# A change to a kernel

A Trainium2 kernel in raw Bass. Each change is traced through the code before it is run; then its result is given, and at the end why.

## The inputs

From the reference program:

~~~python
kernel_name = 'mk_decoder_postln_d1_seqx_r8_c02a98'
~~~

The reference program's inputs, by name, type and shape:

~~~text
x: float32 [16, 128, 256]
ctx_2048: float32 [16, 128, 256]
mask_SxS2_bc0: bool [128, 128]
mask_BxS2_bk0: bool [16, 128]
L0_attn_wq_a: float32 [256, 192]
L0_attn_q_a_ln_w: float32 [192]
L0_attn_wq_b: float32 [192, 3072]
L0_attn_wkv_a: float32 [256, 128]
L0_attn_kv_a_ln_w: float32 [64]
L0_attn_wkv_b: float32 [64, 4096]
L0_attn_wo: float32 [2048, 256]
L0_xattn_Wq: float32 [256, 256]
L0_xattn_bq: float32 [256]
L0_xattn_Wk: float32 [64, 256]
L0_xattn_bk: float32 [64]
L0_xattn_Wv: float32 [64, 256]
L0_xattn_bv: float32 [64]
L0_xattn_Wo: float32 [256, 256]
L0_xattn_bo: float32 [256]
L0_ffn_w_router: float32 [256, 8]
L0_ffn_w_fc: float32 [8, 256, 256]
L0_ffn_w_proj: float32 [8, 256, 256]
~~~

## The kernel

This version passes the check below. Parts that the changes do not touch are left out, as marked.

~~~python
from contextlib import ExitStack
import numpy as np
import concourse.bass as bass
from concourse import mybir
F32 = mybir.dt.float32
F32R = mybir.dt.float32r
BF16 = mybir.dt.bfloat16
U8 = mybir.dt.uint8
U32 = mybir.dt.uint32
ALU = mybir.AluOpType
ACT = mybir.ActivationFunctionType
AX = mybir.AxisListType
B, S, D = 16, 128, 256
KT_D = D // 128
H, QL, KL, DR, DN, DV = 16, 192, 64, 64, 128, 128
QB = QL - 128
HC = 4
NCA = H // HC
XH, G, HD = 32, 8, 8
NCX = XH // HC
HALF = G // 2
SLOT = HALF * HD
E, TOPK = 8, 2
TC = 4
NCH = B // TC
NPX = 4
BIG = 1e30
MLA_SCALE = float((DN + DR) ** -0.5)
XAT_SCALE = float(HD ** -0.5)
RMS_EPS, LN_EPS = 1e-6, 1e-5
def decoder_layer(nc, io):
    with ExitStack() as ctx:
        def sb(name, shape, dt=F32):
            return ctx.enter_context(nc.sbuf_tensor(name, shape, dt))
        def ps(name):
            return ctx.enter_context(nc.psum_tensor(name, [128, 512], F32))
        def sem(name):
            return ctx.enter_context(nc.semaphore(name))
        def f32(t):
            return t.bitcast(F32)
        x2_hbm = nc.dram_tensor("x2_hbm", (B, S, D), F32).ap()
# ... lines 42 to 54 left out
        with nc.sbuf_tensor("stage1", [128, 4096], F32) as stage1:
# ... lines 56 to 62 left out
        with nc.sbuf_tensor("WQh", [128, 2, H, 128], F32R) as WQh:
# ... lines 64 to 68 left out
        VO = sb("VO", [128, H // 2, D])
# ... lines 70 to 96 left out
        KT = sb("KT", [128, 128])
# ... lines 98 to 100 left out
        QT = sb("QT", [128, HC * 128])
# ... lines 102 to 122 left out
        QX = sb("QX", [128, NCX, 128], F32R)
        KX = sb("KX", [128, 2, HALF, 128], F32R)
# ... lines 125 to 141 left out
        def loaded(name, shape, dt=F32):
            return setup_only.enter_context(nc.sbuf_tensor(name, shape, dt))
# ... lines 144 to 195 left out
        a_aT = sem("a_aT")
# ... lines 197 to 203 left out
        p_s = sem("p_s")
# ... lines 205 to 266 left out
        def there(i):
            return not isinstance(i, int) or 0 <= i < B
        def have(eng, s, i, per, k):
            if there(i):
                eng.wait_ge(s, i * per + k)
        def freed(eng, s, i, per, k):
            have(eng, s, i - 1, per, k)
        def mla_chunk(j, c):
            return j + c // NCA, c % NCA
        def xat_chunk(x, c):
            return x + c // NCX, c % NCX
        def pipeline(eng, step):
            for j in range(-1, LOOP_FROM):
                step(j)
            with eng.Fori(LOOP_FROM, B - 2) as j:
                step(j)
            for j in range(B - 2, B + 3):
                step(j)
        def phase_b_begins(j, n):
            return isinstance(j, int) and (j, n) == (B, 0)
        def early_expert(j, n):
            e = (j - B) * NCA + n - 1 if isinstance(j, int) else -1
            return [e] if 0 <= e < E else []
        def first(c):
            return isinstance(c, int) and c == 0
        def final(c):
            return isinstance(c, int) and c == NCH - 1
        def prepare_at(c):
            return E - 1 if first(c) else E - 3
        def route_at(c):
            return E - 1 if first(c) else E - 2
        def chunks(eng, expert):
            with eng.Fori(1, NCH - 1) as c:
                for e in range(E):
                    expert(c, e)
            for e in range(E):
                expert(NCH - 1, e)
        def earlier(eng, s, c, per, k):
            if not first(c) or k > 0:
                eng.wait_ge(s, c * per + k)
        LOOP_FROM = 4
        N_CONST, N_LO = 12, 4
        F_V, F_LN, F_AC = 13, 3 * TC, TC * E
        n_setup = 18
        SETUP = 16 * n_setup
# ... lines 312 to 314 left out
            def bc(ap, n):
                return ap.partition_broadcast(128)
# ... lines 317 to 330 left out
            def load_xT(i):
                freed(sp, a_xs, i, 2, 2)
                sp.dma_start(xT[:], io["xT"][:, :, bass.ds(i * S, S)]).then_inc(d_x, 16)
            def load_x_res(i):
                freed(sp, v_l1, i, 3, 1)
                sp.dma_start(x_res[:], io["x"][i]).then_inc(d_xr, 16)
            def load_ctx(i):
                freed(sp, b_xs, i, 2, 1)
                freed(sp, w_xs, i, 2, 1)
                sp.dma_start(ctxT[:], io["ctxT"][:, :, bass.ds(i * S, S)]).then_inc(d_c, 16)
            def load_pad(i):
                freed(sp, w_cm, i, 1, 1)
                sp.dma_start(pad8[:], io["padmask"][i].partition_broadcast(128)).then_inc(d_p, 16)
            def store_x2(i):
                have(sp, w_x2, i, 1, 1)
                sp.dma_start(x2_hbm[i], x2[:]).then_inc(d_x2, 16)
            def step(j):
                if phase_b_begins(j, 0): load_chunk(0)
                if isinstance(j, int) and j == B + 1: load_chunk(1)
                if there(j + 2): load_xT(j + 2)
                if there(j): load_x_res(j)
                if there(j - 3): store_x2(j - 3)
                if there(j): load_ctx(j)
                if there(j): load_pad(j)
                if isinstance(j, int) and j == -1:
                    sp.wait_ge(s_p, 2 * NCA)
                    sp.dma_start(wfc, io["wfc"]).then_inc(wf_ld, 16)
                    sp.dma_start(wpj, io["wpj"]).then_inc(wf_ld, 16)
            def load_chunk(c):
                if not first(c):
                    sp.wait_ge(f_ac, c * F_AC + (TC - F_AC))
                sp.wait_ge(d_x2, 16 * min(B, TC * (c + 1)) if isinstance(c, int) else 16 * B)
                sp.dma_start(x2c[:], x2_hbm[bass.ds(c * TC, TC)].rearrange("t p d -> p t d")).then_inc(f_ld, 16)
            def store_chunk(c):
                sp.wait_ge(f_ln, c * F_LN + F_LN)
                sp.dma_start(io["out"][bass.ds(c * TC, TC)].rearrange("t p d -> p t d"), y3[:]).then_inc(f_st, 16)
# ... lines 367 to 375 left out
        def _(pe):
# ... lines 377 to 398 left out
            def split_matmul(out, terms):
                for k, (w, m) in enumerate(terms):
                    last = pe.matmul(out, w, m, start=(k == 0), stop=(k == len(terms) - 1))
                return last
# ... lines 403 to 409 left out
            def mla_latents_T(i):
                have(pe, g_qk, i, 3, 3)
                have(pe, v_qk, i, 5, 5)
                freed(pe, v_qT, i, NCA, NCA)
                pe.transpose(qb[:, 0:128], qn[:, 0:128], ident[:])
                pe.transpose(qb[:, 128:256], qn[:, 128:256], ident[:])
                pe.transpose(qb[:, 256:384], kvn[:], ident[:]).then_inc(p_aT, 1)
            def mla_query(i, n):
                if n == 0:
                    have(pe, a_aT, i, 3, 3)
                    have(pe, v_aT, i, 1, 1)
                else:
                    have(pe, v_qT, i, NCA, n)
                hs = slice(HC * n, HC * n + HC)
                split_matmul(qb[:], [(qAh[:], WQh[:, 0, hs, :]), (qAh[:], WQl[:, 0, hs, :]), (qAl[:], WQh[:, 0, hs, :]),
                                     (qBs[:], WQh[:, 1, hs, :]), (qBs[:], WQl[:, 1, hs, :])]).then_inc(p_q, 1)
            def mla_query_T(i, n):
                have(pe, g_rp, i, 2 * NCA, 2 * n + 2)
                for j in range(HC):
                    last = pe.transpose(qb[:, j * 128:(j + 1) * 128], Qs[:, j, :], ident[:])
                last.then_inc(p_qT, 1)
            def mla_scores(i, n):
                have(pe, v_qT, i, NCA, n + 1)
                if n >= 2:
                    have(pe, a_pT, i, NCA, n - 1)
                else:
                    freed(pe, a_pT, i, NCA, n + 3)
                bank = sa[n % 2]
                for j in range(HC):
                    last = pe.matmul(bank[:, j * 128:(j + 1) * 128], QT[:, j * 128:(j + 1) * 128], KT[:],
                                     start=True, stop=True)
                last.then_inc(p_s, 1)
            def mla_probs_T(i, n):
                have(pe, a_ex, i, NCA, n + 1)
                for j in range(HC):
                    last = pe.transpose(sa[n % 2][:, j * 128:(j + 1) * 128], Pa[:, n % 2, j * 128:(j + 1) * 128], ident[:])
                last.then_inc(p_pT, 1)
            def mla_values(i, n):
                have(pe, a_pT, i, NCA, n + 1)
                if n == 0:
                    have(pe, g_kv, i, 1, 1)
                    freed(pe, v_l1, i, 3, 1)
                elif n == 1:
                    have(pe, a_oT, i, NCA, n)
                    have(pe, v_qk, i + 1, 5, 5)
                else:
                    have(pe, a_oT, i, NCA, n)
                for j in range(HC):
                    last = pe.matmul(ob[:, j * 65:(j + 1) * 65], PTa[:, n % 2, j * 128:(j + 1) * 128], kv[:],
                                     start=True, stop=True)
                last.then_inc(p_pv, 1)
            def mla_out_T(i, n):
                have(pe, v_o, i, NCA, n + 1)
                for k in range(2):
                    last = pe.transpose(ob[:, k * 128:(k + 1) * 128],
                                        Oa[:, 2 * k:2 * k + 2, :].rearrange("p h c -> p (h c)"), ident[:])
                last.then_inc(p_oT, 1)
            def mla_project(i):
                have(pe, a_oT, i, NCA, NCA)
                split_matmul(ob[:, 0:D], [(OTa[:, k, :], VO[:, k, :]) for k in range(H // 2)]).then_inc(p_y, 1)
            def xat_x_T(i):
                have(pe, v_x1, i, 1, 1)
                have(pe, w_l2, i - 2, 3, 1)
                for k in range(KT_D):
                    last = pe.transpose(mb[:, k * 128:(k + 1) * 128], x1[:, k * 128:(k + 1) * 128], ident[:])
                last.then_inc(q_xT, 1)
            def xat_qkv(i):
# ... lines 477 to 484 left out
                last.then_inc(q_qkv, 1)
            def xat_keys_T(i):
                have(pe, b_ar, i, 2, 2)
                have(pe, g_ar, i, 2, 1)
                for k in range(2):
                    last = pe.transpose(mb[:, k * 128:(k + 1) * 128],
                                        karr[:, k].rearrange("p a b c -> p (a b c)"), ident[:])
                last.then_inc(q_kT, 1)
            def xat_queries_T(i, half):
                have(pe, g_ar, i, 2, 2)
                if half == 0:
                    have(pe, w_kx, i, 2, 2)
                else:
                    have(pe, b_qx, i, 2, 1)
                for r in range(HC):
                    last = pe.transpose(mb[:, r * 128:(r + 1) * 128],
                                        qarr[:, half * HC + r].rearrange("p a b -> p (a b)"), ident[:])
                last.then_inc(q_qx, 1)
            def xat_scores(i, n):
                if n == 0:
                    have(pe, w_kx, i, 2, 2)
                    freed(pe, w_ms, i, NCX, NCX)
                else:
                    have(pe, w_ms, i, NCX, n)
                if n % HC == 0:
                    have(pe, b_qx, i, 2, n // HC + 1)
                pe.matmul(sx[0][:], QX[:, n, :], KX[:, n // HC].rearrange("p g s -> p (g s)"), start=True, stop=True)\
                  .then_inc(q_s, 1)
            def xat_probs_T(i, n):
                have(pe, b_ex, i, NCX, n + 1)
                if n == 0:
                    freed(pe, b_pT, i, NCX, NCX)
                else:
                    have(pe, b_pT, i, NCX, n)
                for j in range(HC):
                    last = pe.transpose(sx[1][:, j * 128:(j + 1) * 128], Px[:, n % NPX, j * 128:(j + 1) * 128], ident[:])
                last.then_inc(q_pT, 1)
            def xat_values(i, n):
                have(pe, b_pT, i, NCX, n + 1)
                if n == 0:
                    have(pe, g_vx, i, 1, 1)
                    freed(pe, w_o, i, 3, 3)
                for j in range(HC):
                    c = (n * HC + j) * (HD + 1)
                    last = pe.matmul(xo[:, c:c + HD + 1], PTx[:, n % 2, j * 128:(j + 1) * 128],
                                     vx[:, (n // HC) * HALF + j, :], start=True, stop=True)
                last.then_inc(q_pv, 1)
            def xat_out_T(i):
                have(pe, w_o, i, 3, 3)
                have(pe, b_qx, i + 1, 2, 2)
                for k in range(KT_D):
                    last = pe.transpose(mb[:, k * 128:(k + 1) * 128],
                                        Ox[:, k * 16:(k + 1) * 16, :].rearrange("p h c -> p (h c)"), ident[:])
                last.then_inc(q_oT, 1)
            def xat_project(i):
                have(pe, b_oT, i, 1, 1)
                have(pe, w_oT, i, 1, 1)
                terms = []
                for k in range(KT_D):
                    terms += [(OTxh[:, k, :], xwh[:, k, 384:640]), (OTxh[:, k, :], xwl[:, k, 384:640]),
                              (OTxl[:, k, :], xwh[:, k, 384:640])]
                split_matmul(mb[:, 0:D], terms).then_inc(q_y, 1)
            def piece(x, c):
                if c + 3 != NCX and there(xat_chunk(x, c + 3)[0]): xat_scores(*xat_chunk(x, c + 3))
                if there(xat_chunk(x, c + 1)[0]): xat_probs_T(*xat_chunk(x, c + 1))
                if there(x): xat_values(x, c)
            def step(j):
                for n in range(NCA):
                    if phase_b_begins(j, n): prepare_T(0)
                    if n == NCA - 1 and there(j - 1): xat_scores(j - 1, 0)
                    if there(mla_chunk(j, n + 1)[0]): mla_scores(*mla_chunk(j, n + 1))
                    if n == 0 and there(j - 1): mla_project(j - 1)
                    if n == 2 and there(j + 1): mla_latents_T(j + 1)
                    piece(j - 2, 2 * n)
                    if n == 0 and there(j - 3): xat_out_T(j - 3)
                    if n == 1 and there(j - 1): xat_x_T(j - 1)
                    if n == 3 and there(j - 1): xat_queries_T(j - 1, 1)
                    if there(mla_chunk(j, n + 2)[0]): mla_query(*mla_chunk(j, n + 2))
                    if n == 2 and there(j - 1): xat_keys_T(j - 1)
                    if there(j): mla_values(j, n)
                    piece(j - 2, 2 * n + 1)
                    if n == 0 and there(j - 3): xat_project(j - 3)
                    if n == 1 and there(j - 1): xat_qkv(j - 1)
                    if there(j): mla_out_T(j, n)
                    if there(mla_chunk(j, n + 2)[0]): mla_query_T(*mla_chunk(j, n + 2))
                    if there(mla_chunk(j, n + 1)[0]): mla_probs_T(*mla_chunk(j, n + 1))
                    if n == 0 and there(j + 1): mla_latents(j + 1)
                    if n == 2 and there(j - 1): xat_queries_T(j - 1, 0)
                    if phase_b_begins(j, n): route(0)
                    for e in early_expert(j, n): expert(0, e)
            def prepare_T(c):
                pe.wait_ge(f_ld, c * 16 + 16)
                if isinstance(c, int) and c == 0:
                    pe.wait_ge(a_pT, B * NCA)
                    pe.wait_ge(wf_ok, 2)
                elif isinstance(c, int) and c == 1:
                    pe.wait_ge(b_pT, B * NCX)
                for k in range(KT_D):
                    bank = (sa if isinstance(c, int) and c == 0 else sx)[k]
                    for t in range(TC):
                        last = pe.transpose(bank[:, t * 128:(t + 1) * 128], x2c[:, t, k * 128:(k + 1) * 128], ident[:])
                    last.then_inc(f_T, 1)
            def route(c):
                pe.wait_ge(f_ev, c * KT_D + KT_D)
                if isinstance(c, int) and c == 0:
                    pe.wait_ge(v_qT, B * NCA)
                elif isinstance(c, int) and c == 1:
                    pe.wait_ge(w_l2, B * 3)
                bank = qb if isinstance(c, int) and c == 0 else mb
                for t in range(TC):
                    last = split_matmul(bank[:, t * E:(t + 1) * E],
                                        [(x2T[:, k, t * 128:(t + 1) * 128], wr[:, k, :]) for k in range(KT_D)])
                last.then_inc(f_lg, 1)
            def hidden(c, e):
                if e == 0:
                    pe.wait_ge(f_lo, c * KT_D + KT_D)
                for m in range(2):
                    earlier(pe, f_r, c, 2 * E, 2 * (e - 1) + m + 1)
                    terms = []
                    for k in range(KT_D):
                        w = slice(m * 128, (m + 1) * 128)
                        terms += [(wfch[:, k, e, w], x2Th[:, k, :]), (wfcl[:, k, e, w], x2Th[:, k, :]),
                                  (wfch[:, k, e, w], x2Tl[:, k, :])]
                    split_matmul(sa[m][:], terms).then_inc(f_h, 1)
            def project(c, e):
                if isinstance(c, int) and (c, e) == (0, 0):
                    pe.wait_ge(f_v, 1)
                    pe.wait_ge(v_l1, B * 3)
                pe.wait_ge(f_sq, c * (2 * E) + (2 * e + 2))
                for q in range(2):
                    earlier(pe, f_ac, c, F_AC, (e - 1) * TC + 2 * q + 2)
                    for u in range(2):
                        t = 2 * q + u
                        last = split_matmul((qb, ob)[q][:, u * D:(u + 1) * D],
                                            [(h2[:, e % 2, k, t * 128:(t + 1) * 128], wpj[:, e, k, :]) for k in range(KT_D)])
                    last.then_inc(f_y, 1)
            def expert(c, e):
                if e == 0:
                    if not first(c): project(c - 1, E - 1)
                    hidden(c, 0)
                else:
                    hidden(c, e)
# ... lines 627 to 633 left out
        def _(act):
# ... lines 635 to 650 left out
            def mla_split(i):
                have(act, d_x, i, 16, 16)
                freed(act, p_a, i, 1, 1)
                act.activation(xTh[:], xT[:], ACT.Copy).then_inc(a_xs, 1)
            def mla_squares(i):
                have(act, p_a, i, 1, 1)
                freed(act, g_rs, i, 2, 2)
                act.activation(sqj[:], ob[:, 0:QL], ACT.Square, scale=float(QL ** -0.5), accum_out=ms[:, 0:1]).then_inc(a_sq, 1)
                act.wait_ge(a_sq, i * 2 + 1)
                act.activation(sqj[:, 0:KL], ob[:, QL:QL + KL], ACT.Square, scale=float(KL ** -0.5),
                               accum_out=ms[:, 1:2]).then_inc(a_sq, 1)
            def mla_latents_take(i):
                have(act, p_aT, i, 1, 1)
                act.activation(qAh[:], qb[:, 0:128], ACT.Copy).then_inc(a_aT, 1)
                act.activation(qBs[:], qb[:, 128:256], ACT.Copy).then_inc(a_aT, 1)
                act.activation(KT[:], qb[:, 256:384], ACT.Copy).then_inc(a_aT, 1)
            def mla_query_take(i, n):
                have(act, p_q, i, NCA, n + 1)
                act.activation(Qs[:].rearrange("p h c -> p (h c)"), qb[:], ACT.Copy).then_inc(a_q, 1)
            def mla_exp(i, n):
                have(act, g_sub, i, NCA, n + 1)
                act.activation(Pa[:, n % 2, :], Pa[:, n % 2, :], ACT.Exp, scale=MLA_SCALE).then_inc(a_ex, 1)
            def mla_probs_take(i, n):
                have(act, p_pT, i, NCA, n + 1)
                if n >= 2:
                    have(act, p_pv, i, NCA, n - 1)
                else:
                    freed(act, p_pv, i, NCA, n + 3)
                act.activation(PTa[:, n % 2, :], sa[n % 2][:], ACT.Copy).then_inc(a_pT, 1)
            def mla_out_take(i, n):
                have(act, p_oT, i, NCA, n + 1)
                act.activation(OTa[:, 2 * n:2 * n + 2, :].rearrange("p k t -> p (k t)"), ob[:, 0:256], ACT.Copy)\
                   .then_inc(a_oT, 1)
            def xat_split_ctx(i):
                have(act, d_c, i, 16, 16)
                freed(act, q_qkv, i, 1, 1)
                act.activation(xch[:, 2:4, :], ctxT[:], ACT.Copy).then_inc(b_xs, 1)
            def xat_split_x(i):
                have(act, q_xT, i, 1, 1)
                act.activation(xch[:, 0:2, :].rearrange("p k t -> p (k t)"), mb[:, 0:256], ACT.Copy).then_inc(b_xs, 1)
            def xat_arrange_hi(i):
                have(act, w_qkv, i, 1, 1)
                freed(act, q_qx, i, 2, 2)
                act.activation(qarr[:, :, 0:2, :].bitcast(F32R),
                               qkv[:, 0:256].rearrange("p (n c) -> p n c", n=NCX).unsqueeze(2).to_broadcast([128, NCX, 2, SLOT]),
                               ACT.Copy).then_inc(b_ar, 1)
                act.activation(karr[:, :, :, 0, :].bitcast(F32R),
                               qkv[:, 256:320].rearrange("p (n c) -> p n c", n=2).unsqueeze(2).to_broadcast([128, 2, 2, SLOT]),
                               ACT.Copy).then_inc(b_ar, 1)
            def xat_queries_take(i, half):
                have(act, q_qx, i, 2, half + 1)
                freed(act, q_s, i, NCX, (half + 1) * HC)
                act.activation(QX[:, half * HC:(half + 1) * HC, :].rearrange("p n t -> p (n t)"), mb[:], ACT.Copy)\
                   .then_inc(b_qx, 1)
            def xat_exp(i, n):
                have(act, h_sub, i, NCX, n + 1)
                act.activation(Px[:, n % NPX, :], Px[:, n % NPX, :], ACT.Exp, scale=XAT_SCALE).then_inc(b_ex, 1)
            def xat_probs_take(i, n):
                have(act, q_pT, i, NCX, n + 1)
                if n >= 2:
                    have(act, q_pv, i, NCX, n - 1)
                else:
                    freed(act, q_pv, i, NCX, n + NCX - 1)
                act.activation(PTx[:, n % 2, :], sx[1][:], ACT.Copy).then_inc(b_pT, 1)
            def xat_out_take(i):
                have(act, q_oT, i, 1, 1)
                act.activation(OTxh[:].rearrange("p k t -> p (k t)"), mb[:, 0:256], ACT.Copy).then_inc(b_oT, 1)
            def step(j):
                for n in range(NCA):
                    if phase_b_begins(j, n): prepare_T(0)
                    if n == 2 and there(j + 1): mla_latents_take(j + 1)
                    if there(xat_chunk(j - 2, 2 * n + 1)[0]): xat_probs_take(*xat_chunk(j - 2, 2 * n + 1))
                    if there(xat_chunk(j - 2, 2 * n + 2)[0]): xat_exp(*xat_chunk(j - 2, 2 * n + 2))
                    if n == 0 and there(j - 3): xat_out_take(j - 3)
                    if n == 1 and there(j - 1): xat_split_x(j - 1)
                    if n == 3 and there(j - 1): xat_queries_take(j - 1, 1)
                    if there(mla_chunk(j, n + 2)[0]): mla_query_take(*mla_chunk(j, n + 2))
                    if there(mla_chunk(j, n + 1)[0]): mla_exp(*mla_chunk(j, n + 1))
                    if there(xat_chunk(j - 2, 2 * n + 2)[0]): xat_probs_take(*xat_chunk(j - 2, 2 * n + 2))
                    if there(xat_chunk(j - 2, 2 * n + 3)[0]): xat_exp(*xat_chunk(j - 2, 2 * n + 3))
                    if there(j): mla_out_take(j, n)
                    if n == 1 and there(j - 1): xat_arrange_hi(j - 1)
                    if there(mla_chunk(j, n + 1)[0]): mla_probs_take(*mla_chunk(j, n + 1))
                    if n == 0 and there(j + 1): mla_squares(j + 1)
                    if n == 2 and there(j - 1): xat_queries_take(j - 1, 0)
                    if n == 3 and there(j): xat_split_ctx(j)
                    if n == 3 and there(j + 2): mla_split(j + 2)
                    if phase_b_begins(j, n): route(0)
                    for e in early_expert(j, n): expert(0, e)
            def prepare_T(c):
                for k in range(KT_D):
                    act.wait_ge(f_T, c * KT_D + (k + 1))
                    if k == 0 and not first(c):
                        act.wait_ge(f_lo, c * KT_D)
                    bank = (sa if isinstance(c, int) and c == 0 else sx)[k]
                    act.activation(x2T[:, k, :], bank[:], ACT.Copy).then_inc(f_ev, 1)
            def route(c):
                act.wait_ge(f_v, c * F_V + 3)
                act.activation(p2e[:], dd[:], ACT.Exp).then_inc(f_p2, 1)
            def split(c):
                act.wait_ge(f_ev, c * KT_D + KT_D)
                if not first(c):
                    act.wait_ge(f_h, c * (2 * E))
                for k in range(KT_D):
                    act.activation(x2Th[:, k, :], x2T[:, k, :], ACT.Copy).then_inc(f_hi, 1)
            def expert(c, e):
                if e == 0: split(c)
                for m in range(2):
                    act.wait_ge(f_h, c * (2 * E) + (2 * e + m + 1))
                    earlier(act, f_sq, c, 2 * E, 2 * (e - 1) + m + 1)
                    act.activation(hr[:, m, :], sa[m][:], ACT.Relu).then_inc(f_r, 1)
                if e == prepare_at(c) and not final(c): prepare_T(c + 1)
                if e == E - 1 and not final(c): route(c + 1)
            mla_split(0)
            pipeline(act, step)
            chunks(act, expert)
        @block.vector
        def _(dve):
            dve.memset(mhalf[:], -0.5).then_inc(c_ok, 1)
            dve.memset(zero[:], 0.0).then_inc(c_ok, 1)
            dve.memset(rms_eps[:], RMS_EPS).then_inc(c_ok, 1)
            dve.memset(ln_eps[:], LN_EPS).then_inc(c_ok, 1)
            dve.memset(kv[:, KL:KL + 1], 1.0).then_inc(c_ok, 1)
            dve.memset(vx[:, :, HD:HD + 1], 1.0).then_inc(c_ok, 1)
            dve.wait_ge(d_ld, SETUP)
            dve.tensor_tensor(stage3[:, 0:2048].rearrange("p (h c) -> p h c", c=KL),
                              stage3[:, 0:2048].rearrange("p (h c) -> p h c", c=KL),
                              kvln[:].unsqueeze(1).to_broadcast([128, 2 * H, KL]), ALU.mult).then_inc(c_ok, 1)
            dve.wait_ge(c_ok, N_CONST)
            dve.tensor_tensor(wal[:], wa[:], f32(wah[:]), ALU.subtract).then_inc(c_lo, 1)
            dve.tensor_tensor(xwl[:], xw[:], f32(xwh[:]), ALU.subtract).then_inc(c_lo, 1)
            for k in range(2):
                dve.scalar_tensor_tensor(WQl[:, k, :, 0:DR], wpe[:, k], qln[:, k:k + 1], f32(WQh[:, k, :, 0:DR]),
                                         ALU.mult, ALU.subtract).then_inc(c_lo, 1)
            for n in range(NCA):
                hs = slice(HC * n, HC * n + HC)
                for k in range(2):
# ... lines 788 to 792 left out
            def mla_split(i):
                have(dve, a_xs, i, 2, 1)
                dve.tensor_tensor(xTl[:], xT[:], f32(xTh[:]), ALU.subtract).then_inc(a_xs, 1)
            def mla_normalise(i):
                have(dve, g_rs, i, 2, 2)
                freed(dve, p_aT, i, 1, 1)
                freed(dve, g_qk, i, 3, 3)
                freed(dve, g_kv, i, 1, 1)
                dve.tensor_scalar(qraw[:], ob[:, 128:QL], rstd[:, 0:1], None, ALU.mult).then_inc(v_qk, 1)
                dve.tensor_tensor(kc[:], ob[:, 256:320], cosine[:], ALU.mult).then_inc(v_qk, 1)
                dve.tensor_tensor(ks[:].rearrange("p (a c) -> p a c", a=2),
                                  ob[:, 256:320].rearrange("p (a c) -> p a c", a=2)[:, ::-1, :],
                                  sine[:].rearrange("p (a c) -> p a c", a=2), ALU.mult).then_inc(v_qk, 1)
                dve.tensor_scalar(qn[:, 0:128], ob[:, 0:128], rstd[:, 0:1], None, ALU.mult).then_inc(v_qk, 1)
                dve.tensor_scalar(kvn[:, 64:128], ob[:, QL:QL + KL], rstd[:, 1:2], None, ALU.mult).then_inc(v_qk, 1)
            def mla_latents_lo(i):
                have(dve, a_aT, i, 3, 3)
                dve.tensor_tensor(qAl[:], qb[:, 0:128], f32(qAh[:]), ALU.subtract).then_inc(v_aT, 1)
            def mla_rotate_sine(i, n):
                have(dve, a_q, i, NCA, n + 1)
                if n > 0:
                    have(dve, g_rp, i, 2 * NCA, 2 * n)
                else:
                    freed(dve, g_rp, i, 2 * NCA, 2 * NCA)
                dve.tensor_tensor(rsin[:].rearrange("p h (a c) -> p h a c", a=2),
                                  Qs[:, :, 0:DR].rearrange("p h (a c) -> p h a c", a=2)[:, :, ::-1, :],
                                  sine[:].rearrange("p (a c) -> p a c", a=2).unsqueeze(1).to_broadcast([128, HC, 2, DR // 2]),
                                  ALU.mult).then_inc(v_rp, 1)
            def mla_query_T_take(i, n):
# ... lines 822 to 826 left out
                dve.tensor_copy(QT[:], qb[:]).then_inc(v_qT, 1)
            def mla_max(i, n):
                have(dve, p_s, i, NCA, n + 1)
                masked = Pa[:, n % 2, :].rearrange("p (h s) -> p h s", h=HC)
                dve.tensor_tensor(masked, sa[n % 2][:].rearrange("p (h s) -> p h s", h=HC),
                                  causal[:].unsqueeze(1).to_broadcast([128, HC, 128]), ALU.add).then_inc(v_ms, 1)
                if n > 0:
                    have(dve, g_sub, i, NCA, n)
                else:
                    freed(dve, g_sub, i, NCA, NCA)
                have(dve, v_ms, i, NCA, n + 1)
                dve.tensor_reduce(mxa[:], masked, AX.X, ALU.max).then_inc(v_mx, 1)
            def mla_out_norm(i, n):
                have(dve, p_pv, i, NCA, n + 1)
                if n > 0:
                    have(dve, v_o, i, NCA, n)
                else:
                    freed(dve, v_o, i, NCA, NCA)
                o = ob[:, 0:HC * 65].rearrange("p (h c) -> p h c", h=HC)
                dve.reciprocal(rec[:].unsqueeze(2), o[:, :, KL:KL + 1]).then_inc(v_rc, 1)
                have(dve, v_rc, i, NCA, n + 1)
                dve.tensor_tensor(Oa[:], o[:, :, 0:KL], rec[:].unsqueeze(2).to_broadcast([128, HC, KL]), ALU.mult)\
                   .then_inc(v_o, 1)
            def mla_norm_stats(i):
                have(dve, p_y, i, 1, 1)
                have(dve, d_xr, i, 16, 16)
                freed(dve, v_x1, i, 1, 1)
                dve.tensor_tensor(r1[:], x_res[:], ob[:, 0:D], ALU.add).then_inc(v_l1, 1)
                have(dve, v_l1, i, 3, 1)
                dve.bn_stats(st1[:], r1[:]).then_inc(v_l1, 1)
                have(dve, v_l1, i, 3, 2)
                freed(dve, g_l1, i, 2, 2)
                dve.tensor_copy(carry[:], st1[:, 0:1])
                dve.bn_aggr(mv1[:], st1[:]).then_inc(v_l1, 1)
            def mla_norm(i):
                have(dve, g_l1, i, 2, 2)
                freed(dve, q_xT, i, 1, 1)
                freed(dve, g_x1, i, 1, 1)
                dve.tensor_scalar(x1[:], r1[:], mv1[:, 0:1], rs1[:], ALU.subtract, ALU.mult).then_inc(v_x1, 1)
            def xat_split_ctx(i):
                have(dve, b_xs, i, 2, 1)
                dve.tensor_tensor(xcl[:, 2:4, :], ctxT[:], f32(xch[:, 2:4, :]), ALU.subtract).then_inc(w_xs, 1)
            def xat_split_x(i):
                have(dve, b_xs, i, 2, 2)
                dve.tensor_tensor(xcl[:, 0:2, :].rearrange("p k t -> p (k t)"), mb[:, 0:256],
                                  f32(xch[:, 0:2, :].rearrange("p k t -> p (k t)")), ALU.subtract).then_inc(w_xs, 1)
            def xat_bias(i):
                have(dve, q_qkv, i, 1, 1)
                freed(dve, b_ar, i, 2, 2)
                freed(dve, g_ar, i, 2, 2)
                freed(dve, g_vx, i, 1, 1)
                dve.tensor_tensor(qkv[:], mb[:, 0:384], bqkv[:], ALU.add).then_inc(w_qkv, 1)
            def xat_mask(i):
                have(dve, d_p, i, 16, 16)
                freed(dve, q_s, i, NCX, NCX)
                dve.scalar_tensor_tensor(comb[:], pad8[:], -BIG, ssmask[:], ALU.mult, ALU.add).then_inc(w_cm, 1)
            def xat_keys(i, half):
                have(dve, q_kT, i, 1, 1)
                freed(dve, q_s, i, NCX, (half + 1) * HC)
                dve.tensor_tensor(KX[:, half], mb[:, half * 128:(half + 1) * 128].unsqueeze(1).to_broadcast([128, HALF, 128]),
                                  groupsel[:].unsqueeze(2).to_broadcast([128, HALF, 128]), ALU.mult).then_inc(w_kx, 1)
            def xat_max(i, n):
                have(dve, q_s, i, NCX, n + 1)
                if n == 0:
                    have(dve, w_cm, i, 1, 1)
                if n == NCX - 1:
                    freed(dve, w_o, i, 3, 1)
                masked = Px[:, n % NPX, :].rearrange("p (h s) -> p h s", h=HC)
                dve.tensor_tensor(masked, sx[0][:].rearrange("p (h s) -> p h s", h=HC),
                                  comb[:].unsqueeze(1).to_broadcast([128, HC, 128]), ALU.add).then_inc(w_ms, 1)
                have(dve, w_ms, i, NCX, n + 1)
                dve.tensor_reduce(mxx[:, n, :], masked, AX.X, ALU.max).then_inc(w_mx, 1)
            def xat_out_norm(i):
                have(dve, q_pv, i, NCX, NCX)
                o = xo[:, 0:XH * (HD + 1)].rearrange("p (h c) -> p h c", h=XH)
                dve.scalar_tensor_tensor(den[:].unsqueeze(2), mxx[:, NCX - 1, 0:1].unsqueeze(1).to_broadcast([128, XH, 1]), -BIG / 2,
                                         o[:, :, HD:HD + 1], ALU.is_gt, ALU.mult).then_inc(w_o, 1)
                have(dve, w_o, i, 3, 1)
                dve.reciprocal(recx[:], den[:]).then_inc(w_o, 1)
                have(dve, w_o, i, 3, 2)
                freed(dve, q_oT, i, 1, 1)
                dve.tensor_tensor(Ox[:], o[:, :, 0:HD], recx[:].unsqueeze(2).to_broadcast([128, XH, HD]), ALU.mult)\
                   .then_inc(w_o, 1)
            def xat_out_lo(i):
                have(dve, b_oT, i, 1, 1)
                dve.tensor_tensor(OTxl[:].rearrange("p k t -> p (k t)"), mb[:, 0:256],
                                  f32(OTxh[:].rearrange("p k t -> p (k t)")), ALU.subtract).then_inc(w_oT, 1)
            def xat_norm_stats(i):
                have(dve, q_y, i, 1, 1)
                have(dve, g_xb, i, 1, 1)
                freed(dve, w_x2, i, 1, 1)
                dve.tensor_tensor(r2[:], x1b[:], mb[:, 0:D], ALU.add).then_inc(w_l2, 1)
                have(dve, w_l2, i, 3, 1)
                dve.bn_stats(st2[:], r2[:]).then_inc(w_l2, 1)
                have(dve, w_l2, i, 3, 2)
                freed(dve, g_l2, i, 2, 2)
                dve.tensor_copy(carry[:], st2[:, 0:1])
                dve.bn_aggr(mv2[:], st2[:]).then_inc(w_l2, 1)
            def xat_norm(i):
                have(dve, g_l2, i, 2, 2)
                freed(dve, d_x2, i, 16, 16)
                dve.tensor_scalar(x2[:], r2[:], mv2[:, 0:1], rs2[:], ALU.subtract, ALU.mult).then_inc(w_x2, 1)
            def step(j):
                for n in range(NCA):
                    if n == NCA - 1 and there(j - 1): xat_max(j - 1, 0)
                    if there(mla_chunk(j, n + 1)[0]): mla_max(*mla_chunk(j, n + 1))
                    if n == 0 and there(j - 1): mla_norm_stats(j - 1)
                    if n == 1 and there(j + 1): mla_normalise(j + 1)
                    if n == 1 and there(j - 3): xat_norm(j - 3)
                    if n == 2 and there(j + 1): mla_latents_lo(j + 1)
                    if there(xat_chunk(j - 2, 2 * n + 3)[0]): xat_max(*xat_chunk(j - 2, 2 * n + 3))
                    if n == 0 and there(j - 1): mla_norm(j - 1)
                    if n == 0 and there(j - 3): xat_out_lo(j - 3)
                    if n == 1 and there(j - 1): xat_split_x(j - 1)
                    if there(mla_chunk(j, n + 2)[0]): mla_rotate_sine(*mla_chunk(j, n + 2))
                    if n == 2 and there(j - 1):
                        xat_keys(j - 1, 0)
                        xat_keys(j - 1, 1)
                    if there(j): mla_out_norm(j, n)
                    if 2 * n + 4 != NCX and there(xat_chunk(j - 2, 2 * n + 4)[0]): xat_max(*xat_chunk(j - 2, 2 * n + 4))
                    if n == 0 and there(j - 3): xat_norm_stats(j - 3)
                    if n == 1 and there(j - 1): xat_bias(j - 1)
                    if n == 2 and there(j - 1):
                        xat_mask(j - 1)
                    if n == 3 and there(j - 2): xat_out_norm(j - 2)
                    if there(mla_chunk(j, n + 2)[0]): mla_query_T_take(*mla_chunk(j, n + 2))
                    if n == 3 and there(j): xat_split_ctx(j)
                    if n == 3 and there(j + 2): mla_split(j + 2)
                    if phase_b_begins(j, n):
                        route(0)
                        route_weights(0)
                    for e in early_expert(j, n): expert(0, e)
            def after(c, k):
                dve.wait_ge(f_v, c * F_V + k)
            def split(c):
                for k in range(KT_D):
                    dve.wait_ge(f_hi, c * KT_D + (k + 1))
                    dve.tensor_tensor(x2Tl[:, k, :], x2T[:, k, :], f32(x2Th[:, k, :]), ALU.subtract).then_inc(f_lo, 1)
            def route(c):
                dve.wait_ge(f_lg, c + 1)
                bank = qb if isinstance(c, int) and c == 0 else mb
                dve.tensor_copy(lg[:].rearrange("p t e -> p (t e)"), bank[:, 0:TC * E]).then_inc(f_v, 1)
                after(c, 1)
                dve.tensor_copy(carry[:], lg[:, 0, 0:1])
                for t in range(TC):
                    last = dve.max(top[:, t, :], lg[:, t, :])
                last.then_inc(f_v, 1)
                after(c, 2)
                dve.tensor_tensor(dd[:].unsqueeze(2), top[:, :, 1:2], top[:, :, 0:1], ALU.subtract).then_inc(f_v, 1)
                for t in range(TC):
                    last = dve.max_index(topi[:, t, :], top[:, t, :], lg[:, t, :])
                last.then_inc(f_v, 1)
            def route_weights(c):
                after(c, 4)
                dve.tensor_copy(topf[:], topi[:, :, 0:2]).then_inc(f_v, 1)
                dve.wait_ge(f_p2, c + 1)
                dve.tensor_scalar(p2d[:], p2e[:], 1.0, None, ALU.add).then_inc(f_v, 1)
                after(c, 6)
                dve.reciprocal(pr[:, :, 0:1].rearrange("p t a -> p (t a)"), p2d[:]).then_inc(f_v, 1)
                after(c, 7)
                dve.tensor_tensor(pr[:, :, 1:2].rearrange("p t a -> p (t a)"), p2e[:],
                                  pr[:, :, 0:1].rearrange("p t a -> p (t a)"), ALU.mult).then_inc(f_v, 1)
                after(c, 8)
                for oh, a in ((oh1, 0), (oh2, 1)):
                    dve.tensor_tensor(oh[:], eidx[:].unsqueeze(1).to_broadcast([128, TC, E]),
                                      topf[:, :, a:a + 1].to_broadcast([128, TC, E]), ALU.is_equal).then_inc(f_v, 1)
                after(c, 10)
                for oh, a in ((oh1, 0), (oh2, 1)):
                    dve.tensor_tensor(oh[:], oh[:], pr[:, :, a:a + 1].to_broadcast([128, TC, E]), ALU.mult).then_inc(f_v, 1)
            def route_sum(c):
                after(c, 12)
                dve.tensor_tensor(wt[:], oh1[:], oh2[:], ALU.add).then_inc(f_v, 1)
                after(c, 13)
            def accumulate(c, e):
                for t in range(TC):
                    if t % 2 == 0:
                        dve.wait_ge(f_y, c * (2 * E) + (2 * e + t // 2 + 1))
                    if e > 0:
                        dve.wait_ge(f_ac, c * F_AC + ((e - 1) * TC + t + 1))
                    dve.scalar_tensor_tensor(acc[:, t, :], (qb, ob)[t // 2][:, (t % 2) * D:(t % 2 + 1) * D],
                                             wt[:, t, e:e + 1], (x2c if e == 0 else acc)[:, t, :], ALU.mult, ALU.add)\
                       .then_inc(f_ac, 1)
# ... lines 1009 to 1043 left out
        def _(gp):
            gp.wait_ge(c_ok, N_CONST)
            def power(dst, var, tmp, eps, s, i, per=2):
                gp.tensor_tensor(tmp, var, eps.to_broadcast(list(tmp.shape)), ALU.add).then_inc(s, 1)
                gp.wait_ge(s, i * per + 1)
                gp.tensor_tensor(dst, tmp, mhalf[:, 0:1].to_broadcast(list(tmp.shape)), ALU.pow).then_inc(s, 1)
            def mla_rstd(i):
                have(gp, a_sq, i, 2, 2)
                freed(gp, v_qk, i, 5, 5)
                power(rstd[:], ms[:], mse[:], rms_eps[:], g_rs, i)
            def mla_rest(i):
                have(gp, v_qk, i, 5, 3)
                freed(gp, p_aT, i, 1, 1)
                gp.tensor_tensor(kvn[:, 0:64], kc[:], ks[:], ALU.add).then_inc(g_qk, 1)
                gp.tensor_copy(qn[:, 128:192].bitcast(F32R), qraw[:]).then_inc(g_qk, 1)
                have(gp, g_qk, i, 3, 2)
                gp.tensor_tensor(qn[:, 192:256], qraw[:], qn[:, 128:192], ALU.subtract).then_inc(g_qk, 1)
            def mla_keep_values(i):
                have(gp, v_qk, i, 5, 5)
                freed(gp, p_pv, i, NCA, NCA)
                gp.tensor_tensor(kv[:, 0:KL], kvn[:, 64:128], zero[:].to_broadcast([128, KL]), ALU.add).then_inc(g_kv, 1)
            def mla_rotate(i, n):
                have(gp, a_q, i, NCA, n + 1)
                gp.tensor_tensor(rcos[:], Qs[:, :, 0:DR], cosine[:].unsqueeze(1).to_broadcast([128, HC, DR]), ALU.mult)\
                  .then_inc(g_rp, 1)
                have(gp, g_rp, i, 2 * NCA, 2 * n + 1)
                have(gp, v_rp, i, NCA, n + 1)
                gp.tensor_tensor(Qs[:, :, 0:DR], rcos[:], rsin[:], ALU.add).then_inc(g_rp, 1)
            def mla_less_max(i, n):
                have(gp, v_mx, i, NCA, n + 1)
                scores = Pa[:, n % 2, :].rearrange("p (h s) -> p h s", h=HC)
                gp.tensor_tensor(scores, scores, mxa[:].unsqueeze(2).to_broadcast([128, HC, 128]), ALU.subtract)\
                  .then_inc(g_sub, 1)
            def xat_less_max(i, n):
                have(gp, w_mx, i, NCX, n + 1)
                scores = Px[:, n % NPX, :].rearrange("p (h s) -> p h s", h=HC)
                gp.tensor_tensor(scores, scores, mxx[:, n, :].unsqueeze(2).to_broadcast([128, HC, 128]), ALU.subtract)\
                  .then_inc(h_sub, 1)
            def mla_norm(i):
                have(gp, v_l1, i, 3, 3)
                freed(gp, v_x1, i, 1, 1)
                power(rs1[:], mv1[:, 1:2], ve1[:], ln_eps[:], g_l1, i)
            def xat_keep(i):
                have(gp, v_x1, i, 1, 1)
                freed(gp, g_xb, i, 1, 1)
                gp.tensor_tensor(x1k[:], x1[:], zero[:].to_broadcast([128, D]), ALU.add).then_inc(g_x1, 1)
            def xat_keep_biased(i):
                have(gp, g_x1, i, 1, 1)
                freed(gp, w_l2, i, 3, 1)
                gp.tensor_tensor(x1b[:], x1k[:], bo[:], ALU.add).then_inc(g_xb, 1)
            def xat_arrange_lo(i):
                have(gp, b_ar, i, 2, 2)
                gp.tensor_tensor(karr[:, :, :, 1, :],
                                 qkv[:, 256:320].rearrange("p (n c) -> p n c", n=2).unsqueeze(2).to_broadcast([128, 2, 2, SLOT]),
                                 karr[:, :, :, 0, :], ALU.subtract).then_inc(g_ar, 1)
                gp.tensor_tensor(qarr[:, :, 2:4, :],
                                 qkv[:, 0:256].rearrange("p (n c) -> p n c", n=NCX).unsqueeze(2).to_broadcast([128, NCX, 2, SLOT]),
                                 qarr[:, :, 0:2, :], ALU.subtract).then_inc(g_ar, 1)
            def xat_keep_values(i):
                have(gp, w_qkv, i, 1, 1)
                freed(gp, q_pv, i, NCX, NCX)
                gp.tensor_tensor(vx[:, :, 0:HD], qkv[:, 320:384].rearrange("p (g d) -> p g d", g=G),
                                 zero[:].unsqueeze(2).to_broadcast([128, G, HD]), ALU.add).then_inc(g_vx, 1)
            def xat_norm(i):
                have(gp, w_l2, i, 3, 3)
                freed(gp, w_x2, i, 1, 1)
                power(rs2[:], mv2[:, 1:2], ve2[:], ln_eps[:], g_l2, i)
            def step(j):
                for n in range(NCA):
                    if n == NCA - 1 and there(j - 1): xat_less_max(j - 1, 0)
                    if there(mla_chunk(j, n + 1)[0]): mla_less_max(*mla_chunk(j, n + 1))
                    if n == 0 and there(j - 1): mla_norm(j - 1)
                    if n == 1 and there(j + 1): mla_rest(j + 1)
                    if there(xat_chunk(j - 2, 2 * n + 3)[0]): xat_less_max(*xat_chunk(j - 2, 2 * n + 3))
                    if there(mla_chunk(j, n + 2)[0]): mla_rotate(*mla_chunk(j, n + 2))
                    if 2 * n + 4 != NCX and there(xat_chunk(j - 2, 2 * n + 4)[0]):
                        xat_less_max(*xat_chunk(j - 2, 2 * n + 4))
                    if n == 0 and there(j - 3): xat_norm(j - 3)
                    if n == 0 and there(j + 1): mla_rstd(j + 1)
                    if n == 1 and there(j - 1): xat_arrange_lo(j - 1)
                    if n == 2 and there(j - 2): xat_keep_biased(j - 2)
                    if n == 2 and there(j - 1): xat_keep(j - 1)
                    if n == 3 and there(j - 1): xat_keep_values(j - 1)
                    if n == 3 and there(j + 1): mla_keep_values(j + 1)
                    for e in early_expert(j, n): expert(0, e)
                if isinstance(j, int) and j == 0:
                    gp.wait_ge(wf_ld, 32)
                    gp.tensor_copy(wfch[:], wfc).then_inc(wf_ok, 1)
                    gp.wait_ge(wf_ok, 1)
                    gp.tensor_tensor(wfcl[:], wfc, f32(wfch[:]), ALU.subtract).then_inc(wf_ok, 1)
            def norm(c):
                gp.wait_ge(f_ln, c * F_LN + 2 * TC)
                power(rs3[:], mv3[:, :, 1:2].rearrange("p t a -> p (t a)"), ve3[:], ln_eps[:], f_gl, c)
            def expert(c, e):
                for m in range(2):
                    gp.wait_ge(f_r, c * (2 * E) + (2 * e + m + 1))
                    earlier(gp, f_y, c, 2 * E, 2 * (e - 1))
                    gp.tensor_tensor(h2[:, e % 2, m, :], hr[:, m, :], hr[:, m, :], ALU.mult).then_inc(f_sq, 1)
                if e == 0 and not first(c): norm(c - 1)
            pipeline(gp, step)
            chunks(gp, expert)
            norm(NCH - 1)
def kernel(**inputs):
    import concourse.bacc as bacc
    from concourse.bass_utils import run_bass_kernel_spmd
    a = {k: np.asarray(v) for k, v in inputs.items()}
    x, ctx = a["x"], a["ctx_2048"]
    wq_b = a["L0_attn_wq_b"].reshape(QL, H, DN + DR)
    wkv_b = a["L0_attn_wkv_b"].reshape(KL, H, DN + DV)
    rest = slice(128, QL)
    nopeT = wq_b[:, :, :DN].transpose(2, 1, 0)
    qln = a["L0_attn_q_a_ln_w"]
    def group_order(w, axis):
        w = np.moveaxis(w, axis, -1)
        lead = w.shape[:-1]
        w = w.reshape(*lead, 2, HALF, HC, HD).swapaxes(-3, -2).reshape(*lead, XH * HD)
        return np.moveaxis(w, -1, axis)
    def tokens_last(v):
        return v.reshape(B * S, KT_D, 128).transpose(2, 1, 0)
    inv = 1.0 / np.float32(10000.0) ** (np.arange(0, DR, 2, dtype=np.float32) / np.float32(DR))
    angle = np.outer(np.arange(S, dtype=np.float32), inv.astype(np.float32)).astype(np.float32)
    cos, sin = np.cos(angle), np.sin(angle)
    row = np.arange(128)
    arrays = {
        "x": x, "xT": tokens_last(x), "ctxT": tokens_last(ctx),
        "ssmask": a["mask_SxS2_bc0"], "padmask": a["mask_BxS2_bk0"],
        "wa": np.concatenate([a["L0_attn_wq_a"], a["L0_attn_wkv_a"]], axis=1),
        "wqnT": np.concatenate([nopeT, nopeT[:, :, rest]], axis=2),
        "wkvT": np.stack([wkv_b[:, :, :DN].transpose(2, 1, 0), wkv_b[:, :, DN:].transpose(2, 1, 0)], axis=1),
        "wpe": np.stack([wq_b[:128, :, DN:], np.concatenate([wq_b[rest, :, DN:]] * 2)], axis=1),
        "wo": a["L0_attn_wo"],
        "qln": np.stack([qln[:128], np.concatenate([qln[rest]] * 2)], axis=1),
        "kvln": a["L0_attn_kv_a_ln_w"],
        "xw": np.concatenate([group_order(a["L0_xattn_Wq"], 0).T, a["L0_xattn_Wk"].T, a["L0_xattn_Wv"].T,
                              group_order(a["L0_xattn_Wo"], 1).T], axis=1),
        "bqkv": np.concatenate([group_order(a["L0_xattn_bq"], 0), a["L0_xattn_bk"], a["L0_xattn_bv"]]),
        "bo": a["L0_xattn_bo"],
        "wr": a["L0_ffn_w_router"],
# ... lines 1182 to 1187 left out
        "c_eidx": np.tile(np.arange(E, dtype=np.float32), (128, 1)),
# ... lines 1189 to 1191 left out
    io = {k: nc.dram_tensor(f"in_{k}", v.shape, mybir.dt.from_np(v.dtype), kind="ExternalInput").ap()
          for k, v in arrays.items()}
    io["out"] = nc.dram_tensor("out_x", (B, S, D), F32, kind="ExternalOutput").ap()
# ... lines 1195 to 1198 left out
~~~

## The check

Each version is built for the chip and then run in the instruction-level simulator with its race detector on. The run must end, and the outputs must be finite and agree with the reference within bounds. A version can fail by a data race, a semaphore race, a deadlock, NaN or inf, wrong values, a read of memory that it has not written, or a refusal by the build. The simulator fills memory that was never written with NaN and refuses most reads of bytes that still belong to an earlier tile. The race detector takes semaphore waits and drains, with what follows from them, as order. Queue order serves between TensorE's matmuls and transposes, except in the row-tile case below; on another engine it does not order a compute instruction's write after an earlier compute instruction's read, whatever the distance. It also counts as data races, when nothing orders them, two engines on one PSUM bank and 32-partition quadrant, reads included; two matmuls from different row tiles of one tiling mode into one bank and quadrant; and two Pool instructions in which different Q7 cores both read or both write the same 16 partitions, the cores being counted from each operand's start partition. A wait on an engine's compute instruction covers its earlier compute instructions. Most reads of SBUF or PSUM bytes last written under another tensor's name are refused, padding included.

## Change 1, to the kernel above

~~~diff
--- before.py
+++ after.py
@@ -552,15 +552,15 @@
                 for n in range(NCA):
                     if phase_b_begins(j, n): prepare_T(0)
                     if n == NCA - 1 and there(j - 1): xat_scores(j - 1, 0)
+                    if n == 0 and there(j - 1): mla_project(j - 1)
+                    piece(j - 2, 2 * n)
                     if there(mla_chunk(j, n + 1)[0]): mla_scores(*mla_chunk(j, n + 1))
-                    if n == 0 and there(j - 1): mla_project(j - 1)
                     if n == 2 and there(j + 1): mla_latents_T(j + 1)
-                    piece(j - 2, 2 * n)
+                    if n == 2 and there(j - 1): xat_keys_T(j - 1)
                     if n == 0 and there(j - 3): xat_out_T(j - 3)
                     if n == 1 and there(j - 1): xat_x_T(j - 1)
                     if n == 3 and there(j - 1): xat_queries_T(j - 1, 1)
                     if there(mla_chunk(j, n + 2)[0]): mla_query(*mla_chunk(j, n + 2))
-                    if n == 2 and there(j - 1): xat_keys_T(j - 1)
                     if there(j): mla_values(j, n)
                     piece(j - 2, 2 * n + 1)
                     if n == 0 and there(j - 3): xat_project(j - 3)
@@ -718,9 +718,9 @@
             def step(j):
                 for n in range(NCA):
                     if phase_b_begins(j, n): prepare_T(0)
-                    if n == 2 and there(j + 1): mla_latents_take(j + 1)
                     if there(xat_chunk(j - 2, 2 * n + 1)[0]): xat_probs_take(*xat_chunk(j - 2, 2 * n + 1))
                     if there(xat_chunk(j - 2, 2 * n + 2)[0]): xat_exp(*xat_chunk(j - 2, 2 * n + 2))
+                    if n == 2 and there(j + 1): mla_latents_take(j + 1)
                     if n == 0 and there(j - 3): xat_out_take(j - 3)
                     if n == 1 and there(j - 1): xat_split_x(j - 1)
                     if n == 3 and there(j - 1): xat_queries_take(j - 1, 1)
@@ -929,20 +929,21 @@
             def step(j):
                 for n in range(NCA):
                     if n == NCA - 1 and there(j - 1): xat_max(j - 1, 0)
-                    if there(mla_chunk(j, n + 1)[0]): mla_max(*mla_chunk(j, n + 1))
                     if n == 0 and there(j - 1): mla_norm_stats(j - 1)
                     if n == 1 and there(j + 1): mla_normalise(j + 1)
                     if n == 1 and there(j - 3): xat_norm(j - 3)
+                    if there(xat_chunk(j - 2, 2 * n + 3)[0]): xat_max(*xat_chunk(j - 2, 2 * n + 3))
+                    if there(mla_chunk(j, n + 1)[0]): mla_max(*mla_chunk(j, n + 1))
                     if n == 2 and there(j + 1): mla_latents_lo(j + 1)
-                    if there(xat_chunk(j - 2, 2 * n + 3)[0]): xat_max(*xat_chunk(j - 2, 2 * n + 3))
                     if n == 0 and there(j - 1): mla_norm(j - 1)
                     if n == 0 and there(j - 3): xat_out_lo(j - 3)
                     if n == 1 and there(j - 1): xat_split_x(j - 1)
                     if there(mla_chunk(j, n + 2)[0]): mla_rotate_sine(*mla_chunk(j, n + 2))
                     if n == 2 and there(j - 1):
                         xat_keys(j - 1, 0)
+                    if there(j): mla_out_norm(j, n)
+                    if n == 2 and there(j - 1):
                         xat_keys(j - 1, 1)
-                    if there(j): mla_out_norm(j, n)
                     if 2 * n + 4 != NCX and there(xat_chunk(j - 2, 2 * n + 4)[0]): xat_max(*xat_chunk(j - 2, 2 * n + 4))
                     if n == 0 and there(j - 3): xat_norm_stats(j - 3)
                     if n == 1 and there(j - 1): xat_bias(j - 1)
@@ -1111,10 +1112,10 @@
             def step(j):
                 for n in range(NCA):
                     if n == NCA - 1 and there(j - 1): xat_less_max(j - 1, 0)
-                    if there(mla_chunk(j, n + 1)[0]): mla_less_max(*mla_chunk(j, n + 1))
                     if n == 0 and there(j - 1): mla_norm(j - 1)
                     if n == 1 and there(j + 1): mla_rest(j + 1)
                     if there(xat_chunk(j - 2, 2 * n + 3)[0]): xat_less_max(*xat_chunk(j - 2, 2 * n + 3))
+                    if there(mla_chunk(j, n + 1)[0]): mla_less_max(*mla_chunk(j, n + 1))
                     if there(mla_chunk(j, n + 2)[0]): mla_rotate(*mla_chunk(j, n + 2))
                     if 2 * n + 4 != NCX and there(xat_chunk(j - 2, 2 * n + 4)[0]):
                         xat_less_max(*xat_chunk(j - 2, 2 * n + 4))
~~~

### Trace

1. The diff, in order.
   - PE `step`: `mla_project` (`ob`, `p_y`) and `piece(j - 2, 2 * n)` (`sx`, `xo`, `q_s`, `q_pT`, `q_pv`) go ahead of `mla_scores` (`sa`, `p_s`). `xat_keys_T` (`mb`, `q_kT`) goes ahead of `mla_query`.
   - ACT `step`: `mla_latents_take` (`qb`, `KT`, `a_aT`) goes behind `xat_probs_take` and `xat_exp`.
   - DVE `step`: `mla_max` goes behind `mla_norm_stats`, `mla_normalise`, `xat_norm` and `xat_max(2n+3)`. `mla_out_norm` sits between the two `xat_keys` halves.
   - Pool `step`: `mla_less_max` goes behind `mla_norm`, `mla_rest` and `xat_less_max(2n+3)`.
   - No count, shape or wait changes.

2. Can the earlier `piece` block PE? At phase n it issues scores 2n+3, which wait `w_ms` for chunk 2n+2. DVE masks that in phase n-1, as `2 * n + 4`. At n=3 the chunk is (j-1,1) and needs chunk 0, which both PE and DVE place at the head of phase 3. `xat_probs_T` 2n+1 waits `b_ex` from phase n-1's `2 * n + 3`. `xat_values` 2n waits `b_pT` from phase n-1's `2 * n + 2`. All lie one phase back, so `mla_scores` is not held by its own phase.

3. Phase 0, middle trip j=8. `mla_project(7)` waits `a_oT` 32, from `mla_out_take(7,3)` in step 7. DVE `mla_norm_stats(7)` waits `p_y` 8, now even earlier on PE. Pool `mla_norm(7)` waits `v_l1` 24 from it, and DVE `mla_norm` waits `g_l1` 16. Between them DVE does `xat_max(6,3)` and `mla_max(8,1)`, whose `q_s` and `p_s` come from PE's opening calls. `mla_max` with n=1 needs `g_sub` 33, from step 7's last phase. This chain runs forward only.

4. Phase 1. DVE `mla_normalise(9)` now precedes `mla_max(8,2)`. It waits `g_rs` 20; Pool's `mla_rstd(9)` closes phase 0, after `mla_squares`. The body of `mla_latents` is left out, but its call stays at the end of phase 0. Pool `mla_rest(9)` waits three `v_qk` increments, which DVE makes before `mla_max`. `mla_values(8,1)` still waits `v_qk` for i+1 before overwriting `ob`.

5. Phase 2 latents. PE order is piece(6,4), `mla_scores(8,3)`, `mla_latents_T(9)`, `xat_keys_T(7)`, `mla_query(9,0)`. ACT first does `xat_probs_take(6,5)`, fed by that piece, and `xat_exp(6,6)`, whose `h_sub` came in phase 1; then the take. DVE reaches `mla_latents_lo` after `xat_max(6,7)` and `mla_max(8,3)`, both fed before `mla_latents_T`. So `a_aT` 27... corrected: i=9 gives 9·3+3 = 30, and `v_aT` 10; both arrive for `mla_query`.

6. Does the take overwrite `KT` while `mla_scores(8,3)` reads it? No direct wait exists, only `have(act, p_aT, i, 1, 1)`. That increment is on `mla_latents_T(9)`, still issued after `mla_scores(8,3)`. Matmuls complete in program order per the Trainium skill's TensorE page, and a wait on an engine's compute instruction covers its earlier compute instructions. Ordered.

7. `xat_keys_T(7)` earlier in `mb`: it waits `b_ar` 16 and `g_ar` 15. `b_ar` follows `w_qkv`, hence the bias read of `mb`. Both producers sit in phase 1. The next writer, `xat_queries_T(7,0)`, waits `w_kx` 16, so the second DVE half has read by then.

8. Does splitting `xat_keys` make a cycle? Half 1 now waits behind `mla_out_norm(8,2)`, which needs `p_pv` 35. `mla_values(8,2)` waits `a_pT` and `a_oT`, from phase 1, and sits behind `mla_query(9,0)`. None needs `w_kx`. PE's `w_kx` wait comes after `mla_out_T`. Half 1's `q_s` 56 is `xat_scores(6,7)`, from piece(6,4). No cycle.

9. Reuse of buffers. `Pa` slot: `p_s` for n+1 follows `mla_probs_T(n-1)` on PE. `Px` slot 3: `q_s` of chunk 7 follows `xat_probs_T(3)`, from an earlier piece. `comb`: `xat_max(6,7)` waits its own `w_ms` before `xat_mask(7)` writes. `OTa`: `mla_out_take(8,0)` waits `p_oT`, after `mla_project(7)` on PE. `mxa`: `have(dve, g_sub, i, NCA, n)` stands.

10. Ends. At j=-1 only the `there` calls run on PE, ACT, DVE and Pool; scores (0,0) fall at n=3. At j=16, `prepare_T(0)` still leads, no `mla_scores` follows, and `route`/`expert` stay at the phase end. `mla_query_T_take`, `xat_qkv` and `expert` are partly unseen but not moved.

11. No fault was found. Every moved block draws on an earlier phase or on calls ahead of it. The riskiest access is ACT's `KT` write, closed by `have(act, p_aT, i, 1, 1)` with scores ahead of the transposes. A pass is expected.

Verdict before the run: it passes the check (chance of passing: 91 in 100).

### Result

The version passed the check.

## Why change 1 passed

A near version failed with a data race:

~~~text
RaceCondition: Single-core race (core 0)
WRITE(KT) without proper synchronization with prior op READ(KT) which is PE instruction #142, but this WRITE is only synchronized with PE instructions through #138.
Prior Instruction I-418 :  PE Matmult out=[dt.float32@sa1_set+384:[[512, 128], [1, 128]]] in=[dt.float32@KT_set:[[128, 128], [1, 128]], dt.float32@QT_set+384:[[512, 128], [1, 128]]] start_tensor_calc=True stop_tensor_calc=True tile_size=(128, 128) tile_position=(0, 0)  update:S[p_s]++1
Current Instruction I-3345 : ACT Activation out=[dt.float32@KT_set:[[128, 128], [1, 128]]] in=[dt.float32@qb_set+256:[[512, 128], [1, 128]], 0, 1, 0] func=ActivationFunctionType.Copy  update:S[a_aT]++1
~~~

From that version to this one:

~~~diff
--- before.py
+++ after.py
@@ -554,12 +554,12 @@
                     if n == NCA - 1 and there(j - 1): xat_scores(j - 1, 0)
                     if n == 0 and there(j - 1): mla_project(j - 1)
-                    if n == 2 and there(j + 1): mla_latents_T(j + 1)
                     piece(j - 2, 2 * n)
                     if there(mla_chunk(j, n + 1)[0]): mla_scores(*mla_chunk(j, n + 1))
+                    if n == 2 and there(j + 1): mla_latents_T(j + 1)
+                    if n == 2 and there(j - 1): xat_keys_T(j - 1)
                     if n == 0 and there(j - 3): xat_out_T(j - 3)
                     if n == 1 and there(j - 1): xat_x_T(j - 1)
                     if n == 3 and there(j - 1): xat_queries_T(j - 1, 1)
                     if there(mla_chunk(j, n + 2)[0]): mla_query(*mla_chunk(j, n + 2))
-                    if n == 2 and there(j - 1): xat_keys_T(j - 1)
                     if there(j): mla_values(j, n)
                     piece(j - 2, 2 * n + 1)
@@ -719,7 +719,7 @@
                 for n in range(NCA):
                     if phase_b_begins(j, n): prepare_T(0)
-                    if n == 2 and there(j + 1): mla_latents_take(j + 1)
                     if there(xat_chunk(j - 2, 2 * n + 1)[0]): xat_probs_take(*xat_chunk(j - 2, 2 * n + 1))
                     if there(xat_chunk(j - 2, 2 * n + 2)[0]): xat_exp(*xat_chunk(j - 2, 2 * n + 2))
+                    if n == 2 and there(j + 1): mla_latents_take(j + 1)
                     if n == 0 and there(j - 3): xat_out_take(j - 3)
                     if n == 1 and there(j - 1): xat_split_x(j - 1)
@@ -933,7 +933,7 @@
                     if n == 1 and there(j + 1): mla_normalise(j + 1)
                     if n == 1 and there(j - 3): xat_norm(j - 3)
-                    if n == 2 and there(j + 1): mla_latents_lo(j + 1)
                     if there(xat_chunk(j - 2, 2 * n + 3)[0]): xat_max(*xat_chunk(j - 2, 2 * n + 3))
                     if there(mla_chunk(j, n + 1)[0]): mla_max(*mla_chunk(j, n + 1))
+                    if n == 2 and there(j + 1): mla_latents_lo(j + 1)
                     if n == 0 and there(j - 1): mla_norm(j - 1)
                     if n == 0 and there(j - 3): xat_out_lo(j - 3)
~~~

The tightest place is phase 2. There ACT's `mla_latents_take(j + 1)` overwrites `KT`, which `mla_scores(j, 3)` reads for the current item. ACT's only wait there is `have(act, p_aT, i, 1, 1)`, and nothing in it names the scores. It covers them only because PE issues `mla_scores(*mla_chunk(j, n + 1))` before `mla_latents_T(j + 1)`, whose last transpose increments `p_aT`. The checker's rule is that a wait on an engine's compute instruction covers its earlier compute instructions, and the Trainium skill's TensorE page says matmuls start and complete in program order.

The near version put `mla_latents_T` first. Its message names a `KT` read by PE #142 and says ACT's write was synchronized only through #138. Those four instructions match the four score matmuls, since the read is the last one (`sa1_set+384`, with the `p_s` increment); #138 is likely the last transpose. The item is likely 0, at j=0, where `piece` is still idle.

Hunk 1 restores the order. The kernel before change 1 was protected in the same way: `mla_scores` stood ahead of `mla_latents_T`. The moved `xat_keys_T` stays safe in `mb` through its `b_ar` wait before it and the `w_kx` wait in `xat_queries_T` after it.

On a chip. No chip run of this version is shown, and a pass in the simulator leaves that open.

The trace in hindsight. The forecast was right. Step 6 decided it: it found that `KT` has no direct wait and that `p_aT` covers the reads through PE order, exactly what the near version lost.

Step 2 is false in "All lie one phase back", and so in its conclusion that `mla_scores` is not held by its own phase: at n=3, `xat_scores(j - 1, 1)` waits for the `w_ms` of chunk 0, made in that same phase by `xat_max(j - 1, 0)`. That call heads DVE's phase, so no cycle follows.

Step 5 wrote 27 and corrected itself to 30. The other recounted values hold: 33, 20, 16, 15, 35, 56.

Steps 4 and 10 touch left-out bodies, but those calls did not move. The pass bears out, for the simulator, step 8's answer that splitting `xat_keys` makes no cycle.

To carry over. When PE calls are reordered around a transpose that carries a semaphore, check which earlier PE reads its waiter relied on, as here `KT` behind `p_aT`, and that they are still issued before the increment.
